# A change to a kernel

A Trainium2 kernel in raw Bass. Each change is traced through the code before it is run; then its result is given, and at the end why.

## The inputs

From the reference program:

~~~python
kernel_name = 'mk_gnn_ffn_d2_gnn_r16_0528b3'
~~~

The reference program's inputs, by name, type and shape:

~~~text
x: float32 [3125, 256]
src: int32 [50000]
dst: int32 [50000]
edge_type_16: int32 [50000]
edge_weight1: float32 [50000, 1]
L0_gnn_weight: float32 [16, 256, 256]
L0_ffn_gate_w: float32 [256, 16]
L0_ffn_gate_b: float32 [16]
L0_ffn_w1: float32 [16, 256, 512]
L0_ffn_w2: float32 [16, 256, 512]
L0_ffn_w3: float32 [16, 512, 256]
L1_gnn_W1: float32 [256, 256]
L1_gnn_a_src1: float32 [8, 32]
L1_gnn_a_dst1: float32 [8, 32]
L1_gnn_b1: float32 [256]
L1_gnn_W2: float32 [256, 256]
L1_gnn_a_src2: float32 [8, 32]
L1_gnn_a_dst2: float32 [8, 32]
L1_gnn_b2: float32 [256]
L1_ffn_sW1: float32 [256, 256]
L1_ffn_sb1: float32 [256]
L1_ffn_sW2: float32 [256, 128]
L1_ffn_sb2: float32 [128]
L1_ffn_sW3: float32 [128, 256]
L1_ffn_sb3: float32 [256]
L1_ffn_eW1: float32 [4, 256, 128]
L1_ffn_eb1: float32 [4, 128]
L1_ffn_eW2: float32 [4, 128, 64]
L1_ffn_eb2: float32 [4, 64]
L1_ffn_eW3: float32 [4, 64, 256]
L1_ffn_eb3: float32 [4, 256]
L1_ffn_gW: float32 [256, 4]
L1_ffn_gb: float32 [4]
~~~

## The kernel

This version passes the check below. Parts that the changes do not touch are left out, as marked.

~~~python
from contextlib import ExitStack
from itertools import chain, islice
import concourse.bass as bass
from concourse import mybir
F32 = mybir.dt.float32
BF16 = mybir.dt.bfloat16
F32R = mybir.dt.float32r
I32 = mybir.dt.int32
U32 = mybir.dt.uint32
ALU = mybir.AluOpType
ACT = mybir.ActivationFunctionType
AX = mybir.AxisListType.X
P = 128
N = 3125
NT = 25
NP = NT * P
E = 50000
EW = 2 * P
ET = 196
S = 224
NS = NT + 1
SU = ET + NT
D = 256
R = 16
BIG = 1.0e30
CH = 8
CC = 2 * CH
NG4 = 4
NCH = S // CH
HW = 33
MSG = 8 * HW
ROW = MSG + 8
HID = 512
MT = (2 * NP + R * (P - 1)) // P
GT = 5
NGR = NT // GT
NG = 8
LAG = 7
GS = 4
NW = 3
HALF = 15
NX = 3
RB = 40
RG = 25
GIVEN0 = (4 - RG) % 4
KTH = 4096
WHOLE = 12582912.0
class Own:
    def __init__(self, sem):
        self.sem = sem
        self.n = 0
    def put(self, ins):
        ins.then_inc(self.sem, 1)
        self.n += 1
        return self.n
# ... lines 56 to 61 stand in the diff
    chains = list(chains)
    while chains:
        for g in list(chains):
            if next(g, chains) is chains:
                chains.remove(g)
            else:
                yield
def build(nc, a, out):
    with ExitStack() as ctx:
        def sb(name, shape, dt=F32):
            return ctx.enter_context(nc.sbuf_tensor(name, shape, dt))
        def sem(name):
            return ctx.enter_context(nc.semaphore(name))
        def sems(name, n):
            return [sem(f"{name}{i}") for i in range(n)]
        def dram(name, shape, dt=F32):
            return nc.dram_tensor(name, shape, dt, kind="Internal").ap()
        vec, act, ten, pool, sync = nc.vector, nc.scalar, nc.tensor, nc.gpsimd, nc.sync
        PS = ctx.enter_context(nc.psum_tensor("banks", [P, 8, 512], F32))
        B = [PS[:, i, :] for i in range(8)]
        XS = dram("xs", [1 + NP, D])
        YS = dram("ys", [2 * KTH + MT * P, D])
        TR = dram("tr", [NP * R, D])
        HT = [dram(f"ht{i}", [NP, ROW]) for i in range(2)]
        names = ("src", "dst", "rel", "nrm")
        SE = {k: dram("se_" + k, [ET, EW], F32 if k == "nrm" else I32) for k in names}
        RD = dram("rd", [S, EW])
        DLD = dram("dld", [S, EW], BF16)
        OTD = dram("otd", [NCH, P, CC * P], BF16)
        REC = dram("rec", [E, 4], I32)
        X = sb("X", [P, NS, D])
        with nc.sbuf_tensor("XTr", [P, 2, NP], F32R) as XTr:
            pass
        XT = sb("XT", [P, 2, NP])
        ident = sb("ident", [P, P])
        iorow = sb("iorow", [P, P])
        iocol = sb("iocol", [P, 1])
        iorowb = sb("iorowb", [P, P], BF16)
        onec = sb("onec", [P, 1])
        epsc = sb("epsc", [P, 1])
        ioi = sb("ioi", [P, P], I32)
        ioc = sb("ioc", [P, 1], I32)
        ios = sb("ios", [P, 4], I32)
        idx1T = sb("idx1T", [P, 512], I32)
        srcT = sb("srcT", [P, 512], I32)
        nrmT = sb("nrmT", [P, 512])
        dlT = sb("dlT", [P, 512])
        laT = sb("laT", [P, 512])
        doff = {m: sb(f"doff{m}", [1, S], I32) for m in (8, 48, D, MSG)}
        slot_r, slot_g, need = (sb(n, [1, S], I32) for n in ("slot_r", "slot_g", "need"))
        given = sb("given", [1, 64], I32)
        bns = sb("bns", [P, 10, 6])
        mv = sb("mv", [P, NT, 2])
        rstd = sb("rstd", [P, NT])
        xn = sb("xn", [P, 4, D])
        ARENA = 34296
        PARTS = 2 * 2 * R * D + 2 * NX * 2 * P
        PARTS2_AT, PARTS2 = 12216, 16234
        with nc.sbuf_tensor("parts", [P, PARTS], F32R) as parts:
            pass
        with nc.sbuf_tensor("below", [P, PARTS2_AT], F32):
            with nc.sbuf_tensor("parts2", [P, PARTS2], F32R) as parts2:
                pass
        arena = sb("arena", [P, ARENA])
        top = [0]
        def take(n, dt=F32):
            v = arena[:, top[0]:top[0] + n]
            top[0] += n
            assert top[0] <= ARENA, top[0]
            return v if dt == F32 else v.bitcast(dt)
        def take_parts(n):
            t, base, size = (parts, 0, PARTS) if top[0] < PARTS2_AT else (parts2, PARTS2_AT, PARTS2)
            v = t[:, top[0] - base:top[0] - base + n]
            top[0] += n
            assert top[0] - base <= size, top[0]
            return v
        dv, ac, pl = Own(sem("own_dve")), Own(sem("own_act")), Own(sem("own_pool"))
        bar = sem("bar")
        d_out = sem("d_out")
        def arrive(eng):
# ... lines 142 to 174 left out
        def dve_norm(L, before, keep=None, after=None):
# ... lines 176 to 208 left out
        def pe_norm(L, keep=None, then=None):
# ... lines 210 to 222 left out
        def act_norm(L, then=None):
# ... lines 224 to 258 left out
        ahead = [take(RL, dt=I32)[0:RW] for _ in range(2)]
# ... lines 260 to 386 left out
        V, H, cur, hits = (take(VB) for _ in range(4))
# ... lines 388 to 393 left out
        s_in, s_rec, s_back, s_se, s_io, s_hi, s_mm, s_pos, s_raw, s_wd, s_end = (sem("sort_" + n) for n in (
            "in", "rec", "back", "se", "io", "hist", "mm", "pos", "raw", "used", "end"))
        def unsorted(eng, body):
            eng.wait_ge(k_ok, FLAG)
            reg = eng.alloc_register("unsorted")
            eng.load([reg], flagi[0:1, 0:1])
# ... lines 400 to 598 left out
        def bank(eng, name):
            return [[eng.alloc_register(f"{name}{k}_{i}") for i in range(CH)] for k in range(2)]
        class Offsets:
# ... lines 602 to 604 left out
            def load(self, s0):
                self.eng.load(self.regs[(s0 // CH) % 2], self.table[0:1, s0:s0 + CH])
# ... lines 607 to 619 left out
        OTs = [take(CC * P // 2, dt=BF16) for _ in range(NO)]
# ... lines 621 to 669 left out
        def pe_gather():
            ten.wait_ge(ev_ok, 8 * NT)
            ten.wait_ge(tb_ok, 1)
            for s in range(SU):
                n, k, i = s % NG, (s // CH) % 2, s % CH
                if i == 0:
                    ten.load(rp[k], slot_r[0:1, s:s + CH])
                    ten.load(rw[k], need[0:1, s:s + CH])
# ... lines 678 to 687 left out
        def dve_gather():
            vec.wait_ge(tm_ok, 8 * NT)
            vec.wait_ge(tb_ok, 4)
            for s in range(SU + LAG):
# ... lines 692 to 699 left out
                if s >= LAG:
                    q = s - LAG
                    if q % CH == 0:
                        xo.load(q)
# ... lines 704 to 716 left out
        wx2 = [take(2 * 272).rearrange("p (k c) -> p k c", k=2) for _ in range(2)]
        bb2 = [take(D) for _ in range(2)]
# ... lines 719 to 739 left out
        avb2 = [take(2 * D).rearrange("p (s c) -> p s c", s=2) for _ in range(2)]
# ... lines 741 to 754 left out
        oh2 = [by_tile(R) for _ in range(2)]
        both, sums, first = ([take(n * R) for n in (HALF, NT - HALF)] for _ in range(3))
# ... lines 757 to 760 left out
        posf, row_, til_ = (take(2 * NT).rearrange("p (k t) -> p k t", k=2) for _ in range(3))
# ... lines 762 to 765 left out
        W1 = [take(2 * HID).rearrange("p (k h) -> p k h", k=2) for _ in range(NW)]
        W2 = [take(2 * HID).rearrange("p (k h) -> p k h", k=2) for _ in range(NW)]
        W3 = [take(4 * D).rearrange("p (k d) -> p k d", k=4) for _ in range(NW)]
        ix_at = top[0] - 4 * D
        XGt = [take(D) for _ in range(NW)]
        xTt = [take(2 * P).rearrange("p (k c) -> p k c", k=2) for _ in range(2)]
        sil = [take(512) for _ in range(2)]
        hid = [take(512) for _ in range(2)]
        yst = [take(D) for _ in range(2)]
# ... lines 775 to 1004 left out
        rsp = [[sync.alloc_register(f"rs{k}_{i}") for i in range(16)] for k in range(2)]
        wv = [a[n].rearrange("e (k p) h -> p e k h", p=P) for n in ("L0_ffn_w1", "L0_ffn_w2", "L0_ffn_w3")]
        def sp_tile(j):
            b = j % NW
            if j % 16 == 0:
                sync.load(rsp[(j // 16) % 2], eji[0:1, j:j + 16])
# ... lines 1011 to 1157 left out
        OHb = [take(CC * P // 2, dt=BF16).rearrange("p (s c) -> p s c", c=P) for _ in range(2)]
# ... lines 1159 to 1164 left out
        ao_ = Offsets(vec, rv, MSG, (NS - 1) * MSG)
# ... lines 1166 to 1173 left out
        as_ok, spread_ok, scan_ok, back_ok, sm_ok, sb_ok, mx_ok, vv_ok, sp_ok, ee_ok, x_in, x_ok = (sem(n) for n in (
            "as_ok", "spread_ok", "scan_ok", "back_ok", "sm_ok", "sb_ok", "mx_ok", "vv_ok", "sp_ok", "ee_ok", "x_in", "x_ok"))
        w_ok, f_in, f_ok, pr_ok, ad_ok, ob_ok, oh_ok = (sem(n) for n in (
            "w_ok", "f_in", "f_ok", "pr_ok", "ad_ok", "ob_ok", "oh_ok"))
# ... lines 1178 to 1181 left out
        def steps_of(c):
            return min(CH, SU - c * CH)
# ... lines 1184 to 1212 left out
        def pool_gat(L):
            for b in range(4):
                pool.wait_ge(d_ht[b], 16 * (L + 1) * (7, 6, 6, 6)[b])
            for b in range(ET):
                if b % 4 == 0 and b > 4:
                    pool.wait_ge(ld_ok, ET * (L + 1) + b - 4)
                if b % 4 == 0 and b + 3 >= RG:
                    n = (b + 4 - RG) // 4
                    if n % 16 == 0 or b < RG:
                        pool.load(firsts[n % 16:], given[0:1, n:n - n % 16 + 16])
                    pool.reg_alu(gone, firsts[n % 16], 1, ALU.max)
                    pool.reg_alu(past, gone, L * NCH * CH, ALU.add)
                    pool.wait_ge(w_ok, past)
                    pool.sem_inc(room_ok, 1)
                for h in range(2):
                    q, o = 2 * b + h, (2 * (b % RG) + h) * ROW
                    pool.indirect_dma_start(Gall[:, o:o + ROW], None, HT[L],
                                            bass.IndirectOffsetOnAxis(ap=srcT[:, q:q + 1], axis=0)).then_inc(d_g[b % NG], 16)
        def ends_and_places(eng, L, c):
            b, k = c % 2, L * NCH + c
            if c > 1:
                eng.wait_ge(scan_ok, k - 1)
            eng.dma_start(rep[b], RD[c * CH:(c + 1) * CH, :].rearrange("s (o c) -> s o c", o=1)
                          .to_broadcast([CH, 8, EW])).then_inc(d_rep[b], 16)
            if c > 1:
                eng.wait_ge(spread_ok, L * NCH + c - 1)
            eng.dma_start(OT[b], OTD[c]).then_inc(d_ot[b], 16)
        def sp_gat(L):
            ends_and_places(sync, L, 0)
            ends_and_places(sync, L, 1)
            for b in range(ET):
                sp_block(L + 1, b)
        def act_gat(L):
            def scores(c):
                k = L * NCH + c
                ga_.load(c * CH)
                act.load([have], need[0:1, c * CH + CH - 1:c * CH + CH])
                act.reg_alu(more, have, 1, ALU.max)
                act.reg_alu(more2, more, ET * (L + 1), ALU.add)
                act.wait_ge(ld_ok, more2)
                if c > 1:
                    act.wait_ge(sc_ok, L * NCH + c - 1)
                    act.wait_ge(ee_ok, k - 1)
                for j in range(CH):
                    act.copy(AS[c % 2].rearrange("p (a s h) -> p s a h", a=2, h=8)[:, j],
                             block_at(ga_.at(c * CH + j))[:, :, MSG:ROW]).then_inc(as_ok, 1)
            def masks(c):
                b, k = c % 2, L * NCH + c
                if c > 1:
                    act.wait_ge(oh_ok, k - 1)
                    act.wait_ge(mx_ok, k - 1)
                for j in range(CC):
                    q = c * CC + j
                    v = ac.put(act.activation(OHb[b][:, j, :], iorow[:, :], ACT.Abs, scale=-1.0, bias=dlT[:, q:q + 1]))
                act.wait_ge(ac.sem, v)
                act.activation(OHb[b], OHb[b], ACT.Relu, scale=-1.0, bias=onec[:, 0:1]).then_inc(ob_ok, 1)
            def widen(c):
                b, k = c % 2, L * NCH + c
                act.wait_ge(ob_ok, k + 1)
                if c > 1:
                    act.wait_ge(pr_ok, 2 * (L * NCH + c - 1))
                act.copy(OH[b], OHb[b]).then_inc(oh_ok, 1)
            masks(0)
            for i in range(-2, NCH):
                n, q = i + 1, i + 2
                if 0 <= q < NCH:
                    scores(q)
                if 0 <= n < NCH:
                    if n:
                        act.wait_ge(f_in, L * (NCH - 1) + n)
                        act.activation(fc, fc, ACT.Exp).then_inc(f_ok, 1)
                    widen(n)
                    act.wait_ge(x_in, L * NCH + n + 1)
                    act.activation(EX[n % 2], EE, ACT.Exp).then_inc(x_ok, 1)
                    if n + 2 < NCH:
                        ends_and_places(act, L, n + 2)
                if q + 1 < NCH and q >= 0:
                    masks(q + 1)
        def pe_gat(L):
            def scores(c):
                k = L * NCH + c
                ten.wait_ge(as_ok, CH * (k + 1))
                if c:
                    ten.wait_ge(sm_ok, k)
                for n in range(2):
                    t = ten.transpose(B[7][0:8 * CH, n * P:(n + 1) * P], AS[c % 2][:, n * 8 * CH:(n + 1) * 8 * CH], ident[:, :])
                t.then_inc(sc_ok, 1)
            def expand(c):
                b, k = c % 2, L * NCH + c
                ten.wait_ge(sp_ok, k + 1)
                ten.wait_ge(d_ot[b], 16 * (L * NCH // 2 + c // 2 + 1))
                if c:
                    ten.wait_ge(ee_ok, k)
                for j in range(CC):
                    t = TB[:, bass.ds(to_.at(c * CH + j // 2), 48)]
# ... lines 1308 to 1320 stand in the diff
                    ten.wait_ge(vv_ok, k)
                for j in range(CC):
                    n = 25 * (j // 2)
                    mm = ten.matmul(B[6][:, n:n + 25], OHb[b][:, j, :], SB[:, j, 0:25], start=(j % 2 == 0), stop=(j % 2 == 1))
                mm.then_inc(mx_ok, 1)
            def products(c, j0, j1):
                b, k = c % 2, L * NCH + c
                for j in range(j0, min(j1, steps_of(c))):
                    n, t = j % 4, SU * L + c * CH + j
                    ten.wait_ge(w_ok, CH * k + j + 1)
                    if j == 0:
                        ten.wait_ge(oh_ok, k + 1)
                    if c * CH + j > 3:
                        ten.wait_ge(ad_ok, t - 3)
                    ten.matmul(B[n][:, 0:MSG], OH[b][:, 2 * j, :], WG[:, j, 0, :], start=True, stop=False)
                    mm = ten.matmul(B[n][:, 0:MSG], OH[b][:, 2 * j + 1, :], WG[:, j, 1, :], start=False,
                                    stop=True)
                return mm
# ... lines 1339 to 1356 stand in the diff
                ins.wait_op(dv.sem, ready, "sem-ge")
                return ins
            n = dv.put(put(lambda: vec.tensor_copy(place(0), src), n))
            yield
            n = dv.put(put(lambda: vec.tensor_tensor(rest, src, place(0), ALU.subtract), n))
            yield
            n = dv.put(put(lambda: vec.tensor_copy(place(1), rest), n))
            yield
            n = dv.put(put(lambda: vec.tensor_tensor(rest, rest, place(1), ALU.subtract), n))
            yield
            put(lambda: vec.tensor_copy(place(2), rest), n).then_inc(last, 1)
            yield
        def heads_of(v):
            return v.rearrange("p (n h) -> p n h", h=8)
        def dve_gat(L):
            state = {}
            def after_own(ins, n):
                ins.wait_op(dv.sem, n, "sem-ge")
                return dv.put(ins)
            def leaky(dst, src, n):
                vec.wait_ge(dv.sem, n)
                return dv.put(vec.scalar_tensor_tensor(dst, src, 0.2, src, ALU.mult, ALU.max))
            def tables(c):
                mx = mo_.at(c * CH)
                v = after_own(vec.tensor_tensor(ln_, M[:, bass.ds(mx, 8 * CH)], tad[:, bass.ds(mo_.at(c * CH), 8 * CH)],
                                                ALU.add), state["max"])
                yield
                v = leaky(ln_, ln_, v)
                yield
                if c:
                    f = dv.put(vec.tensor_tensor(lo_, Mo, tad[:, bass.ds(mo_.at(c * CH), 8)], ALU.add))
                    yield
                    f = leaky(lo_, lo_, f)
                    yield
                    vec.wait_ge(dv.sem, f)
                    vec.tensor_tensor(fc, lo_, ln_[:, 0:8], ALU.subtract).then_inc(f_in, 1)
                    vec.wait_ge(spread_ok, L * NCH + c)
                def place(t):
                    o = TB[:, bass.ds(tb_.at(c * CH), 48 * CH)].rearrange("p (n c) -> p n c", c=48)
                    return o[:, :, 8 + 16 * t:16 + 16 * t]
                yield from thirds(place, heads_of(ln_), heads_of(tmid), sp_ok, v)
            def adds(c, j0, j1):
                for j in range(j0, min(j1, steps_of(c))):
                    t = SU * L + c * CH + j
                    if c or j:
                        vec.wait_ge(ad_ok, t)
                    if j == 0 and "rescaled" in state:
                        vec.wait_ge(dv.sem, state["rescaled"])
                    o = ACC[:, bass.ds(ao_.at(c * CH + j), MSG)]
                    ins = vec.tensor_tensor(o, o, B[j % 4][:, 0:MSG], ALU.add)
                    if j < 4:
                        ins.wait_op(pr_ok, 2 * (L * NCH + c) + 1, "sem-ge")
                    else:
                        ins.wait_op(pr_ok, 2 * (L * NCH + c + 1), "sem-ge")
                    ins.then_inc(ad_ok, 1)
                    yield
            def ends(c):
                k = L * NCH + c
                vec.wait_ge(d_rep[c % 2], 16 * (L * NCH // 2 + c // 2 + 1))
                vec.wait_ge(sc_ok, L * NCH + c + 1)
                vec.tensor_tensor_scan(SC, rep[c % 2], B[7][0:8 * CH, 0:EW], -BIG, ALU.add, ALU.max).then_inc(scan_ok, 1)
                yield
                la = laT[:, c * CC:(c + 1) * CC].rearrange("p (s o) -> p s o", o=1)
                vec.wait_ge(back_ok, k + 1)
                vec.tensor_tensor(SM.rearrange("p (s a) h -> p s a h", a=2),
                                  B[7][:, EW:EW + P].rearrange("p (a s h) -> p s a h", a=2, h=8),
                                  la.rearrange("p (s a) o -> p s a o", a=2).to_broadcast([P, CH, 2, 8]),
                                  ALU.mult).then_inc(sm_ok, 1)
                yield
                vec.wait_ge(sm_ok, k + 1)
                yield from thirds(lambda t: SB[:, :, (0, 9, 17)[t]:(8, 17, 25)[t]], SM, SM, sb_ok, 0)
            def across(c):
                k = L * NCH + c
                la = laT[:, c * CC:(c + 1) * CC].rearrange("p (s o) -> p s o", o=1)
                dv.put(vec.tensor_copy(SB[:, :, 8:9], la))
                yield
            def values(c):
                k = L * NCH + c
                pm = B[6][:, 0:25 * CH].rearrange("p (s c) -> p s c", c=25)
                mo_.load(c * CH)
                vec.wait_ge(mx_ok, k + 1)
                v = dv.put(vec.tensor_scalar(vp, pm[:, :, 8], -1.0, BIG, ALU.add, ALU.mult))
                yield
                u = dv.put(vec.tensor_copy(VV, pm[:, :, 17:25]))
                yield
                for t in (9, 0):
                    vec.wait_ge(dv.sem, u)
                    u = dv.put(vec.tensor_tensor(VV, VV, pm[:, :, t:t + 8], ALU.add))
                    yield
                vec.wait_ge(dv.sem, u)
                vec.tensor_tensor(VV, VV, vp.rearrange("p (s o) -> p s o", o=1).to_broadcast([P, CH, 8]),
                                  ALU.add).then_inc(vv_ok, 1)
                yield
                state["max"] = after_own(vec.tensor_copy(Mo, M[:, bass.ds(mo_.at(c * CH), 8)]), state["max"])
                yield
                for j in range(CH):
                    if j == 0:
                        vec.wait_ge(vv_ok, k + 1)
                    o = M[:, bass.ds(mo_.at(c * CH + j), 8)]
                    state["max"] = after_own(vec.tensor_tensor(o, o, VV[:, j, :], ALU.max), state["max"])
                    yield
            def weights_of(c):
                k = L * NCH + c
                pe = PS[:, 4:6, 0:384].rearrange("p b (s c) -> p b s c", c=48)
                e4 = EE.rearrange("p (b s) c -> p b s c", b=2)
                g4 = AS[c % 2].rearrange("p (b s c) -> p b s c", b=2, c=8)
                vec.wait_ge(spread_ok, L * NCH + c + 1)
                v = dv.put(vec.tensor_tensor(e4, pe[:, :, :, 0:8], g4, ALU.add))
                yield
                for t in (16, 32):
                    vec.wait_ge(dv.sem, v)
                    v = dv.put(vec.tensor_tensor(e4, e4, pe[:, :, :, t:t + 8], ALU.add))
                    yield
                v = leaky(EE, EE, v)
                yield
                for t in (8, 24):
                    vec.wait_ge(dv.sem, v)
                    v = dv.put(vec.tensor_tensor(e4, e4, pe[:, :, :, t:t + 8], ALU.subtract))
                    yield
                vec.wait_ge(dv.sem, v)
                vec.tensor_tensor(e4, e4, pe[:, :, :, 40:48], ALU.subtract).then_inc(ee_ok, 1)
                yield
                vec.wait_ge(ee_ok, k + 1)
                vec.tensor_scalar(EE, EE, 0.0, None, ALU.min).then_inc(x_in, 1)
                yield
            def weigh(c):
# ... lines 1483 to 1495 stand in the diff
            def open_sums(c):
                if c:
                    vec.wait_ge(f_ok, L * (NCH - 1) + c)
                    vec.wait_ge(ad_ok, SU * L + c * CH)
                    o = ACC[:, bass.ds(ao_.at(c * CH), MSG)].rearrange("p (h c) -> p h c", c=HW)
                    f = fc.rearrange("p (h o) -> p h o", o=1).to_broadcast([P, 8, HW])
                    state["rescaled"] = dv.put(vec.tensor_tensor(o, o, f, ALU.mult))
                yield
            state["max"] = dv.put(vec.memset(M, -BIG))
            first = dv.put(vec.memset(lo_, 0.0))
            for _ in thirds(lambda t: TB3[:, :, 16 * t:16 * t + 8], heads_of(tad), heads_of(ft), dv.sem, first):
# ... lines 1507 to 1516 stand in the diff
                        t = slice(g * GT, g * GT + GT)
# ... lines 1518 to 1528 stand in the diff
        def dve_heads(g, done):
            t0 = g * GT
            vec.tensor_tensor(O[g % 3].rearrange("p t (h c) -> p (t h) c", c=32), acc3[:, t0 * 8:(t0 + GT) * 8, 0:32],
                              ft[:, t0 * 8:(t0 + GT) * 8].rearrange("p (n o) -> p n o", o=1).to_broadcast([P, 8 * GT, 32]),
                              ALU.mult).then_inc(done, 1)
        def pool_first_layer():
            pl.put(pool.memset(ACC[:, LOW:], 0.0))
        def dve_first_layer():
            vec.memset(hst, 1.0).then_inc(one_ok, 1)
            dve_norm(LN2, dve_combine)
            dv.put(vec.memset(ACC[:, 0:LOW], 0.0))
        def dve_second_layer():
            dve_denominators()
            vec.memset(hst, 1.0).then_inc(one_ok, 1)
            for g in range(NGR + 1):
                if g < NGR:
                    b = g % 3
                    if g > 2:
                        vec.wait_ge(tp_ok, ELU + (g - 2) * GT)
                    dve_heads(g, nm_ok)
                    vec.wait_ge(nm_ok, g + 1)
                    vec.tensor_tensor(O[b], O[b], bb2[0].rearrange("p (o c) -> p o c", o=1).to_broadcast([P, GT, D]),
                                      ALU.add).then_inc(el_in, 1)
                if g:
                    b = (g - 1) % 3
                    vec.wait_ge(el_ok, g)
                    step(vec.tensor_scalar(O2[b], O2[b], 1.0, -1.0, ALU.min, ALU.add))
                    vec.scalar_tensor_tensor(O[b], O[b], 0.0, O2[b], ALU.max, ALU.add).then_inc(xn_ok, 5)
        def act_second_layer():
            go = act_project(1)
            def exps(g):
                act.wait_ge(el_in, g + 1)
                act.activation(O2[g % 3], O[g % 3], ACT.Exp).then_inc(el_ok, 1)
            exps(0)
            for i in range(NT):
                if i % GT == 0 and i // GT + 1 < NGR:
                    exps(i // GT + 1)
                act_turned(ELU, i)
                if i > 1:
                    go(i - 2)
            for i in (NT - 2, NT - 1):
                go(i)
        def pe_second_layer():
            go = pe_project(1)
            for i in range(NT):
                pe_turn(ELU, i, O[i // GT % 3][:, i % GT, :], ELU + i + 1 if i % GT == 0 else 0)
                if i > 1:
                    ten.wait_ge(xt_ok, ELU + i - 1)
                    go(i - 2)
            ten.wait_ge(xt_ok, ELU + NT)
            for i in (NT - 2, NT - 1):
                go(i)
        def pool_second_layer():
            for g in range(NGR):
                t0 = g * GT
                pool.wait_ge(nm_ok, g + 1)
                if g == 0:
                    pool.memset(ACC[:, NT * MSG:], 0.0)
                pool.memset(ACC[:, t0 * MSG:(t0 + GT) * MSG], 0.0)
        top[0] = base0
        lg4, m84, i84, i8f4, t2_, wts, wt2 = (by_tile(n, dt) for n, dt in (
            (8, F32), (8, F32), (8, U32), (8, F32), (2, F32), (8, F32), (8, F32)))
        wTh, wTl = ([take_parts(512) for _ in range(2)] for _ in range(2))
        H1h, H1l = (take_parts(2 * 512).rearrange("p (k n) -> p k n", k=2) for _ in range(2))
        H2h, H2l = (take_parts(512) for _ in range(2))
        Eph, Epl = (take_parts(2 * 512).rearrange("p (q n) -> p q n", q=2) for _ in range(2))
        E1h = take_parts(4 * 512).rearrange("p (e n) -> p e n", e=4)
        low_end = top[0]
        assert low_end <= O_AT + 3 * GT * D <= PARTS2_AT
        top[0] = PARTS2_AT
        xlo3 = take_parts(2 * NP).rearrange("p (k n) -> p k n", k=2)
        NRAW = raw_end - raw_at
        w_hi, w_lo = take_parts(NRAW), take_parts(NRAW)
        B5h, B5l = take_parts(D), take_parts(D)
        sel = take_parts(2 * P).rearrange("p (q h c) -> p q h c", q=2, h=2)
        E1l = take_parts(4 * 512).rearrange("p (e n) -> p e n", e=4)
        assert top[0] <= LATER, (top[0], LATER)
        rel = [nrmT, dlT, laT, srcT[:, :].bitcast(F32)]
        xhi3 = XTr
        def both_parts(n0, n, pattern, **kw):
# ... lines 1609 to 1633 left out
        def heads_and_rest(g):
            t0 = g * GT
            dve_heads(g, nm_ok)
            yield
            vec.wait_ge(nm_ok, NGR + g + 1)
            vec.wait_ge(dv.sem, dv.put(vec.tensor_tensor(X[:, t0:t0 + GT, :], X[:, t0:t0 + GT, :], O[g % 3], ALU.add)))
            yield
# ... lines 1641 to 1715 left out
        def pe_last_norm():
            def logits(tc):
# ... lines 1718 to 1724 left out
                for n, (x, k, w) in enumerate(terms):
# ... lines 1726 to 1729 left out
                    yield
            def back(tc):
                ten.wait_ge(lc_ok, tc + 1)
                for q in range(width(tc) // P):
                    i = tc * 4 + q
                    ten.transpose(B[7][:, i * 4:(i + 1) * 4], lgT[tc % 2][:, q * P:(q + 1) * P],
                                  ident[0:4, 0:4]).then_inc(lg_ok, 1)
            for g in range(NGR):
                of_run = logits(g - 1) if g else none()
                for i in range(g * GT, g * GT + GT):
# ... lines 1740 to 1745 left out
                    if i == g * GT and g > 1:
                        back(g - 2)
                    for _ in islice(of_run, 2):
                        pass
            for tc in range(INSIDE, NTC):
                back(tc - 1)
                for _ in logits(tc):
                    pass
            back(NTC - 1)
# ... lines 1755 to 1951 left out
        def _(eng):
# ... lines 1953 to 1969 left out
        def _(eng):
# ... lines 1971 to 1995 left out
        def _(eng):
# ... lines 1997 to 2023 left out
        def _(eng):
# ... lines 2025 to 2049 left out
        def _(eng):
# ... lines 2051 to 2096 left out
~~~

## The check

Each version is built for the chip and then run in the instruction-level simulator with its race detector on. The run must end, and the outputs must be finite and agree with the reference within bounds. A version can fail by a data race, a semaphore race, a deadlock, NaN or inf, wrong values, a read of memory that it has not written, or a refusal by the build. The simulator fills memory that was never written with NaN and refuses most reads of bytes that still belong to an earlier tile.

## Change 1, to the kernel above

~~~diff
--- before.py
+++ after.py
@@ -56,6 +56,9 @@
 def weave(*chains):
     for _ in turns_of(*chains):
         pass
+def pause(n):
+    for _ in range(n):
+        yield
 def none():
     return iter(())
 def turns_of(*chains):
@@ -1308,13 +1311,14 @@
                     mm = ten.matmul(B[4 + j % 2][:, 48 * (j // 2):48 * (j // 2) + 48], OT[b][:, j * P:(j + 1) * P], t,
                                     start=True, stop=True)
                 return mm
-            def maxima(c):
-                b, k = c % 2, L * NCH + c
-                ten.wait_ge(scan_ok, k + 1)
+            def back(c):
+                ten.wait_ge(scan_ok, L * NCH + c + 1)
                 for n in range(2):
                     t = ten.transpose(B[7][:, EW + n * 8 * CH:EW + (n + 1) * 8 * CH], SC[:, n * P:(n + 1) * P],
                                       ident[0:8 * CH, 0:8 * CH])
                 t.then_inc(back_ok, 1)
+            def maxima(c):
+                b, k = c % 2, L * NCH + c
                 ten.wait_ge(ob_ok, k + 1)
                 ten.wait_ge(sb_ok, k + 1)
                 if c:
@@ -1339,18 +1343,21 @@
             for i in range(-2, NCH):
                 c, n, q = i, i + 1, i + 2
                 c_on, n_on, q_on = (0 <= k < NCH for k in (c, n, q))
-                if q_on:
-                    scores(q)
                 if n_on:
                     to_.load(n * CH)
-                if c_on:
+                if c_on and steps_of(c) > 4:
                     products(c, 4, 8).then_inc(pr_ok, 1)
                 if n_on:
                     expand(n).then_inc(spread_ok, 1)
                 if q_on:
+                    scores(q)
+                    back(q)
+                if n_on:
+                    products(n, 0, 2)
+                if q_on:
                     maxima(q)
                 if n_on:
-                    products(n, 0, 4).then_inc(pr_ok, 1)
+                    products(n, 2, 4).then_inc(pr_ok, 1)
         def thirds(place, src, rest, last, n):
             def put(go, ready):
                 ins = go()
@@ -1483,13 +1490,13 @@
                 k = L * NCH + c
                 gv_.load(c * CH)
                 vec.wait_ge(x_ok, k + 1)
-                for j in range(CH):
+                for j in range(steps_of(c)):
                     gm = block_at(gv_.at(c * CH + j))[:, :, 0:MSG].rearrange("p a (h c) -> p a h c", c=HW)
                     ex = EX[c % 2].rearrange("p (a s) h -> p a s h", a=2)[:, :, j, :].rearrange("p a (h o) -> p a h o", o=1)
                     vec.tensor_tensor(WG[:, j].rearrange("p a (h c) -> p a h c", c=HW), gm, ex.to_broadcast([P, 2, 8, HW]),
-                                      ALU.mult).then_inc(w_ok, 1)
-                    if j == 1:
-                        ao_.load(c * CH)
+                                      ALU.mult).then_inc(w_ok, 1 + CH - steps_of(c) if j + 1 == steps_of(c) else 1)
+                    if j == 1 and c + 1 < NCH:
+                        ao_.load((c + 1) * CH)
                     if j == 3 and c + 1 < NCH:
                         tb_.load((c + 1) * CH)
                     yield
@@ -1507,10 +1514,17 @@
                 pass
             dv.n += 1
             tb_.load(0)
+            ao_.load(0)
             for i in range(-2, NCH):
                 c, n, q = i, i + 1, i + 2
                 c_on, n_on, q_on = (0 <= k < NCH for k in (c, n, q))
-                weave(tables(n) if n_on else none(), chain(adds(c, 0, 4) if c_on else none(), across(q) if q_on else none()))
+                if n_on:
+                    weave(tables(n))
+                if c_on:
+                    weave(adds(c, 4, 8))
+                if n_on:
+                    weave(open_sums(n))
+                    weave(weights_of(n))
                 scan = ends(q) if q_on else none()
                 if L and i == -2:
                     for g in range(NGR):
@@ -1518,11 +1532,8 @@
                         vec.tensor_tensor(X[:, t, :], X[:, t, :],
                                           bb2[1].rearrange("p (o c) -> p o c", o=1).to_broadcast([P, GT, D]), ALU.add)
                 weave(islice(scan, 1))
-                weave(weights_of(n) if n_on else none(), scan)
-                late = adds(c, 4, 8) if c_on else none()
-                weave(islice(late, 1))
-                weave(chain(turns_of(weigh(n) if n_on else none(), late), open_sums(n) if n_on else none()),
-                      values(q) if q_on else none())
+                weave(turns_of(weigh(n), chain(pause(5), adds(n, 0, 4))) if n_on else none(),
+                      chain(scan, across(q), pause(2), values(q)) if q_on else none())
         def dve_denominators():
             step(vec.tensor_scalar(ft[:, 0:NS * 8], acc3[:, :, 32], 1e-16, None, ALU.add))
             step(vec.reciprocal(ft[:, 0:NS * 8], ft[:, 0:NS * 8]))
~~~

### Trace

1. The diff, hunk by hunk.
- `pause(n)` is a new generator that yields n times and issues nothing.
- PE `maxima` is split. `back(c)` takes the wait on `scan_ok` and the transposes of `SC` into `B[7]` with `back_ok`. `maxima` keeps `ob_ok`, `sb_ok`, `vv_ok` and the matmuls into `B[6]`.
- The PE loop becomes: products(c,4,8), expand(n), scores(q), back(q), products(n,0,2), maxima(q), products(n,2,4).
- `weigh` runs `steps_of(c)` steps, with a larger last increment of `w_ok`. `ao_.load` moves one chunk ahead.
- `ao_.load(0)` comes before the DVE loop. tables, adds(c,4,8), open_sums and weights_of become serial.
- The last weave pairs weigh(n) and adds(n,0,4) with `chain(scan, across(q), pause(2), values(q))`. `across(q)` used to be woven before `ends(q)`.

2. Counts of the last chunk. ET = 196 and NT = 25, so SU = 221, CH = 8 and NCH = 28. `steps_of(27)` = min(8, 221 - 216) = 5. `weigh(27)` increments `w_ok` by 1 four times, then at j = 4 by 1 + 8 - 5 = 4, a total of 8. PE at j = 4 waits for `CH * k + 5` and sees at least that once the fifth write is done. `products(27,4,8)` issues j = 4 only, so `mm` is bound. `pr_ok` still gets two increments a chunk. These counts agree.

3. Does `ao_` hold the right chunk? `ao_.load(0)` fills parity 0. `weigh(0)` at j = 1 loads chunk 1 into parity 1, while adds(0,0,4) read parity 0. The next trip issues adds(0,4,8) from parity 0, then open_sums(1) from parity 1, and only then does `weigh(1)` load chunk 2 into parity 0. At c = 27 no further load is made, and the second layer reloads chunk 0. Whether `rv` is shared with another `Offsets` is in left-out lines. As far as the printed lines go, the registers are right.

4. Does the new order deadlock? For i = -2, PE runs scores(0), back(0) and maxima(0). DVE runs the first step of ends(0) (the scan), then SM, the thirds, across and values. Each finds its producer earlier.
For i = -1, DVE issues tables(0) (`sp_ok`), so PE expand(0) gives `spread_ok`, and weights_of(0) follows. PE scores(1) wants `sm_ok` 1, given on the trip before. back(1) wants `scan_ok` 2, given by `islice(scan, 1)`.
In the woven part the inner turns go weigh, pause, weigh, pause, so w0 to w3 take outer turns 1, 3, 5 and 7, and the first add is turn 12. The other chain spends one turn on SM, five on thirds, one on across and two on pause, so values' `mx_ok` wait is turn 10. maxima(1) needs `sb_ok` (turn 6) and products(0,0,2), which need `w_ok` 2 (turn 3). products(0,2,4) need `w_ok` 4 (turn 7), before the add at turn 12 waits `pr_ok`. No cycle appears.

5. Reuse of WG and of banks 0 to 3. weigh(n) overwrites `WG[:, j]`, which products(c,4,8) read. adds(c,4,8) waits `pr_ok` at `2 * (L * NCH + c + 1)` before weigh(n) is issued on the same engine, so those reads are finished. products(1,0,2) at t = 8 waits `ad_ok` 5, and the adds on banks 0 to 3 are issued on the trip's own earlier part. Closed by `ten.wait_ge(ad_ok, t - 3)`.

6. Bank 7. The scan reads `B[7][..., 0:EW]`, and `back` writes the second half after `ten.wait_ge(scan_ok, L * NCH + c + 1)`. SM reads that half after `back_ok`, and the next scores(q) wait for `sm_ok` at k. The accesses to this bank stay apart.

7. Who orders column 8 of SB? The reader is `ten.matmul(B[6][:, n:n + 25], OHb[b][:, j, :], SB[:, j, 0:25], ...)`, columns 0 to 24. The three parts cover `(0, 9, 17)[t]` to `(8, 17, 25)[t]`: columns 0-7, 9-16 and 17-24. Column 8 comes only from `across`: `dv.put(vec.tensor_copy(SB[:, :, 8:9], la))`. It raises `own_dve`, not `sb_ok`.
The reader's waits are `ob_ok` (ScalarE), `sb_ok` at k + 1 and, for c > 0, `vv_ok` at k, the previous chunk's values. `sb_ok` is raised by the last instruction of `thirds`, `put(lambda: vec.tensor_copy(place(2), rest), n).then_inc(last, 1)`.

8. The order before the change: `across(q)` was issued in the first weave of the trip, ahead of `ends(q)`. The thirds then took `n = dv.put(...)` counts above that of `across`, and the final instruction carried `ins.wait_op(dv.sem, ready, "sem-ge")`. So `sb_ok` implied that column 8 had been written.

9. The order after it, at c = 0: `chain(scan, across(q), ...)` exhausts `ends(0)` first, so the `sb_ok` increment goes with the fifth thirds instruction and `across(0)` is issued after it. Once `sb_ok` is 1, PE may start the sixteen matmuls of maxima(0) on `SB[:, j, 0:25]`, while DVE is issuing or running the copy into column 8.
Does any other wait lie between? `back_ok`, `sm_ok` and `scan_ok` all precede it, and `pause(2)` issues nothing. `values(0)` waits `mx_ok`, which is PE after the read. Nothing makes PE wait for `across`. The Trainium skill's architecture page says that engines run in parallel and synchronize only through semaphores, so program order on DVE does not bind PE.

10. The same gap recurs for every later c. At c = 1, `vv_ok` 1 comes from values(0), well before across(1). weigh(1) instructions may be interleaved, which widens the gap. If the read comes first at c = 0, column 8 holds whatever lay in the arena. Later chunks would take the preceding chunk's `la`, and thus wrong masks in `vp`. Those are consequences of the same missing order.

11. Weighing. The counts, registers and wait cycles hold on the printed lines. The fault is the move of `across` behind the `sb_ok` increment. The write of `SB[:, :, 8:9]` by VectorE and its read by TensorE have no ordering on any schedule, so the race detector should meet it at the first chunk of the first layer. A stale read is possible on some timings, but the unordered pair is certain. The forecast is a data race on SB.

Verdict before the run: it fails with a data race (chance of passing: 4 in 100).

### Result

The version failed with a data race.

~~~text
RaceCondition: Single-core race (core 0)
READ(arena) without proper synchronization with prior op WRITE(arena) which is DVE instruction #1487, but this READ is only synchronized with DVE instructions through #1486.
Prior Instruction I-47092 : DVE TensorCopy out=[dt.bfloat16@arena_set+52408:[[68592, 128], [26, 16]]] in=[dt.float32@laT_set:[[512, 128], [1, 16]]]  update:S[own_dve]++1
Current Instruction I-26936 :  PE Matmult wait:S[sb_ok]>=1 out=[dt.float32@banks_set+3072:[[4096, 128], [1, 25]]] in=[dt.bfloat16@arena_set+52400:[[68592, 128], [1, 25]], dt.bfloat16@arena_set+52816:[[68592, 128], [1, 128]]] start_tensor_calc=True stop_tensor_calc=False tile_size=(128, 128) tile_position=(0, 0) 
~~~

## Trying a fix

Steps 7 to 9 found this fault. The prior write #1487 is the `across` copy at 52408, column 8 of `SB` based at 52400. The PE matmul's `sb_ok` wait reaches only #1486, the last of `thirds`. `across(q)` must precede the remaining `scan`.

~~~diff
--- before.py
+++ after.py
@@ -1534,5 +1534,5 @@
                 weave(islice(scan, 1))
                 weave(turns_of(weigh(n), chain(pause(5), adds(n, 0, 4))) if n_on else none(),
-                      chain(scan, across(q), pause(2), values(q)) if q_on else none())
+                      chain(across(q), scan, pause(2), values(q)) if q_on else none())
         def dve_denominators():
             step(vec.tensor_scalar(ft[:, 0:NS * 8], acc3[:, :, 32], 1e-16, None, ALU.add))
~~~

The later `dv.put` counts of `thirds` include `across`, so its final `own_dve` wait makes `sb_ok` cover column 8. The previous `values` has already waited `mx_ok`, so overwriting column 8 is ordered too. `sb_ok` moves to turn 7, still before the `mx_ok` wait at turn 10; the chain's length is unchanged. What remains is a second fault in the reordered loops that this race hid, though the printed waits show none. Chance of passing: 87 in 100.

The patched version passed the check.

The run confirms the forecast: the race is gone and no second fault shows in the check; the patched version was not run on a chip. The patch cures the fault by moving `across(q)` ahead of the unfinished part of `scan`. It gives up only the freedom to issue that copy after `thirds`; the split of `maxima`, the serial steps and the pauses stay. The try's "must" is too strict: this order is enough but not the only cure, since a semaphore raised by the copy and awaited in `maxima` before its matmuls would also order column 8.

## Why change 1 failed

The deciding rule, that engines synchronize only through semaphores, is on the Trainium skill's architecture page. Before the change, the `thirds` waits on `own_dve` after the first, whose count is 0, used counts above that of `across`, so `sb_ok` implied column 8 too. A chip would be exposed as well: PE could read a stale column 8, which feeds the mask `vp` (not run).

The trace in hindsight. The forecast was right, and steps 7 to 9 decided it.

Step 10 is false in "weigh(1) instructions may be interleaved": at c = 1 the trip is i = -1, so n = 0 and the woven chain is `weigh(0)`.

Recounted and right for the failing version: 221 steps, 28 chunks, 5 steps and 8 increments in the last chunk, turns 6, 7, 10 and 12, and the `ad_ok` wait of 5.

Step 3 left the sharing of `rv` open because those lines are left out. The failure does not settle it directly; the patched version, which keeps that code, passed the check.

To carry over. When a producer is moved behind other work on its engine, check that some wait of its reader can still be met only once the producer has completed. This matters most where the old cover came only from the producer's being issued ahead of the instruction that signals the reader, as `across` was ahead of the `thirds` here.
